# A change to a kernel

A Trainium2 kernel in raw Bass. Each change is traced through the code before it is run; then its result is given, and at the end why.

## The inputs

From the reference program:

~~~python
kernel_name = 'mk_decoder_preln_d1_seqx_r2_07b9dd'
~~~

The reference program's inputs, by name, type and shape:

~~~text
x: float32 [2, 2048, 512]
ctx_1024: float32 [2, 154, 512]
L0_attn_w_qkv: float32 [512, 1536]
L0_attn_proj_matrix: float32 [16, 32, 128]
L0_attn_w_out: float32 [512, 512]
L0_attn_b_out: float32 [512]
L0_xattn_Wq: float32 [512, 512]
L0_xattn_bq: float32 [512]
L0_xattn_Wk: float32 [512, 512]
L0_xattn_bk: float32 [512]
L0_xattn_Wv: float32 [512, 512]
L0_xattn_bv: float32 [512]
L0_xattn_Wo: float32 [512, 512]
L0_xattn_bo: float32 [512]
L0_ffn_router_w: float32 [512, 8]
L0_ffn_w_gate: float32 [8, 512, 256]
L0_ffn_w_up: float32 [8, 512, 256]
L0_ffn_w_down: float32 [8, 256, 512]
L0_ffn_ws_gate: float32 [512, 512]
L0_ffn_ws_up: float32 [512, 512]
L0_ffn_ws_down: float32 [512, 512]
~~~

## The kernel

This version passes the check below. Parts that the changes do not touch are left out, as marked.

~~~python
import itertools
from contextlib import ExitStack
import concourse.bass as bass
import numpy as np
from concourse import mybir
F32 = mybir.dt.float32
F32R = mybir.dt.float32r
BF16 = mybir.dt.bfloat16
ALU = mybir.AluOpType
ACT = mybir.ActivationFunctionType
AX = mybir.AxisListType
P = 128
HI, LO = 0, 1
PASSES = ((HI, HI), (HI, LO), (LO, HI))
D = 512
C = D // P
H = 16
HD = D // H
HG = P // HD
G = H // HG
F = 128
TB = 512
TT = TB // P
KEYS = 154
KREM = KEYS - P
KPAD = 32
CTXW = P + KPAD + P
# ... lines 28 to 30 left out
UNITS = E + 2
# ... lines 32 to 35 left out
QSLOTS = 8
# ... lines 37 to 44 left out
def x3_part(x3_dram, n):
    per = C * TB // X3_PART
    return x3_dram[n // per][:, n % per * X3_PART:(n % per + 1) * X3_PART]
def constants():
    ident = np.eye(P, dtype=np.float32)
# ... lines 50 to 56 stand in the diff
            spread[32 * quad[p] + g, g, p] = 1
    pick = (np.arange(P)[:, None] % HD == np.arange(E)).astype(np.float32)
# ... lines 59 to 65 stand in the diff
def decoder_kernel(nc, a, out):
    NB = a["x"].shape[0]
    BLK = a["x"].shape[1] // TB
    NBLK = NB * BLK
    x_blk = a["x"].rearrange("b (k t p) d -> (b k) p t d", t=TT, p=P)
    out_bat = out.rearrange("b (n p) d -> b p n d", p=P)
# ... lines 72 to 78 stand in the diff
    with ExitStack() as whole:
        ident = whole.enter_context(nc.sbuf_tensor("ident", [P, P], F32))
        half = whole.enter_context(nc.sbuf_tensor("half", [P, TT], F32))
        bk = whole.enter_context(nc.sbuf_tensor("bk", [P, C], F32))
        stage = whole.enter_context(nc.sbuf_tensor("stage", [P, 3 * C * D], F32))
        q_out = [whole.enter_context(nc.semaphore(f"q_out{n}")) for n in range(2)]
        xq_out = [whole.enter_context(nc.semaphore(f"xq_out{n}")) for n in range(2)]
        x2_out = [whole.enter_context(nc.semaphore(f"x2_out{n}")) for n in range(2)]
        x3_out = whole.enter_context(nc.semaphore("x3_out"))
        first = First()
        first.bk = bk
        with ExitStack() as places:
            def place(name, shape, dt=F32):
                return places.enter_context(nc.sbuf_tensor("first_" + name, shape, dt))
            place("skipped", [P, 2 * FT * D * 2])
            with nc.sbuf_tensor("first_keys", [P, H * (P + KPAD)], F32), nc.sbuf_tensor("first_ctx", [P, C, CTXW], F32) as ctx:
# ... lines 95 to 100 left out
        for name in ("ctx_in", "x_in", "const_in", "sum_set", "w_hi", "w_lo", "t_set"):
            first.sems[name] = whole.enter_context(nc.semaphore("first_" + name))
        with ExitStack() as linear:
            kv_w = linear.enter_context(nc.sbuf_tensor("kv_w", [P, NB, H, HD], F32))
            ks_w = linear.enter_context(nc.sbuf_tensor("ks_w", [P, NB, H, HD], F32))
            f_w = linear.enter_context(nc.sbuf_tensor("f_w", [3 * HD, H, F], F32R))
            qk3 = linear.enter_context(nc.sbuf_tensor("qk3", [3 * HD, H, TB], F32R))
            q_in = [linear.enter_context(nc.semaphore(f"li_q_in{g}")) for g in range(G)]
            with nc.sbuf_tensor("w_kv", [P, 2, 2, C, D], F32R) as w_kv:
                pass
            qp = linear.enter_context(nc.sbuf_tensor("qp", [P, QSLOTS, TB], F32))
            with nc.sbuf_tensor("qp_rest", [P, H - QSLOTS, TB], F32) as qp_rest:
                pass
            wq = linear.enter_context(nc.sbuf_tensor("wq", [P, 2, C, D], F32R))
# ... lines 115 to 123 stand in the diff
    def __init__(self):
        self.sems = {}
def a_rows(stage, f, row, half):
    at = (2 * row + half) * 2 * P
    return unit_slot(stage, f)[:, at:at + 2 * P]
def load_group(sp, q_dram, b, g, q3, landed):
    cols = slice(g * HG * TB, (g + 1) * HG * TB)
    for r, part in enumerate((HI, LO, HI)):
        sp.dma_start(q3[r * HD:(r + 1) * HD].bitcast(F32).rearrange("p h t -> p (h t)")[:, cols],
                     q_dram[b, part][:, cols]).then_inc(landed, 16)
def project(nc, a, NBLK, BLK, x_blk, q_dram, ident, f_w, k3, q_in, q_out, kv_w, ks_w, w_kv, first_heads, half,
            stage):
    NB = NBLK // BLK
    STEPS = G * TT
# ... lines 138 to 180 left out
    for key in itertools.chain(*LAST_STEPS):
# ... lines 182 to 184 left out
    JOBS = [(0, "T", t) for t in range(TT)]
# ... lines 186 to 190 left out
    for key in JOBS:
# ... lines 192 to 194 left out
    with ExitStack() as ctx:
        def sb(name, shape, dt=F32):
            return ctx.enter_context(nc.sbuf_tensor("pr_" + name, shape, dt))
        def sem(name):
            return ctx.enter_context(nc.semaphore("pr_" + name))
# ... lines 200 to 217 left out
        f_in, next_in, const_in, const_set = sem("f_in"), sem("next_in"), sem("const_in"), sem("const_set")
        zero_set = sem("zero_set")
# ... lines 220 to 225 left out
        def bank_of(key):
            return pj[POS[key] % BANKS]
# ... lines 228 to 237 left out
        with nc.Block() as block:
# ... lines 239 to 405 left out
                def norm(m, t):
                    dve.wait_ge(rstd_set, m + 1)
                    nc.vector.tensor_scalar(x[:, t], x[:, t], mv[:, t, 0:1], rstd[:, t:t + 1],
                                            ALU.subtract, ALU.mult).then_inc(xn_set, 1)
# ... lines 410 to 510 left out
            def _(pe):
                def bank_free(key):
                    n = POS[key] - BANKS
                    if n >= 0 and JOBS[n][1] == "V":
                        pe.wait_ge(act_read, ACT_AT[JOBS[n]])
                    elif n >= 0:
                        pe.wait_ge(dve_read, DVE_AT[JOBS[n]])
                def piece(key, lo, hi):
# ... lines 519 to 523 left out
                    for n in range(lo, hi):
# ... lines 525 to 534 left out
                        else:
                            c, (s, m) = n // 3, PASSES[n % 3]
                            g = key[2]
                            cols = slice(g * P, (g + 1) * P)
# ... lines 539 to 578 left out
                def kv(i, n):
# ... lines 580 to 584 left out
                    first, last = i % BLK == 0 and n == 0, i % BLK == BLK - 1 and t == TT - 1
# ... lines 586 to 617 left out
                            head(HG * (g - 1) + t)
                for t in range(TT):
# ... lines 620 to 637 stand in the diff
        m = {"XQ": i - 1, "ND": i + 1 if job[1] < G - 1 else i}.get(job[0], i)
        return m if 0 <= m < NBLK else None
    JOBS = []
    for i in range(-1, NBLK + 1):
        for s in range(SLOTS):
            for job in PLAN[s]:
                m = block_of(i, job)
                if job[0] != "ND" and m is not None and (len(job) == 2 or job[2] == 0):
                    JOBS.append((m, *job[:2]))
    POS = {key: n for n, key in enumerate(JOBS)}
    with ExitStack() as ctx:
        def sb(name, shape, dt=F32):
            return ctx.enter_context(nc.sbuf_tensor("li_" + name, shape, dt))
        def sem(name):
            return ctx.enter_context(nc.semaphore("li_" + name))
        wo = sb("wo", [P, 2, C, D], F32R)
# ... lines 654 to 661 stand in the diff
        den = sb("den", [P, 2, TB])
        xq = sb("xq", [P, 2, 2, TB], F32R)
# ... lines 664 to 668 left out
        pause = sb("pause", [P, 1])
        h_bank = [ctx.enter_context(nc.psum_tensor(f"li_h_bank{n}", [P, 512], F32)) for n in range(HBANKS)]
# ... lines 671 to 692 stand in the diff
            engine.wait_ge(num_full, n // HG + 1 if n < QSLOTS else (n + H - QSLOTS) // HG + 1)
        def turns(slot):
# ... lines 695 to 697 left out
        with nc.Block() as block:
            @block.sync
            def _(sp):
                def load_q(b, g):
                    sp.wait_ge(h_full, H * (b - 2) + HG * (g + 1))
                    if b == NBLK - 1 and g == 0:
                        for landed in q_out:
                            sp.wait_ge(landed, 16 * Q_DMAS * NBLK)
                    load_group(sp, q_dram, b, g, q3, q_in[g])
                def query_out(m, g):
# ... lines 708 to 720 stand in the diff
                        sp.wait_ge(o_taken, TT * (i + 1))
                        sp.dma_start(x1_dram[i], x[:].rearrange("p t d -> p (t d)")).then_inc(x1_out, 16)
                    if now and s == 7 and i + 1 < NBLK:
                        sp.wait_ge(x1_out, 16 * (i + 1))
                        sp.wait_ge(xn_set, TT * (i + 1))
                        sp.dma_start(x[:], x_blk[i + 1]).then_inc(x_in, 16)
                    if i == NBLK - 1 and s == 0:
                        sp.wait_ge(h_full, H * (NBLK - 1))
# ... lines 729 to 731 left out
                    if i == 0 and s == 7:
                        sp.wait_ge(wo_lo, 1)
                        sp.wait_ge(wq_lo, 1)
                        for n, name in enumerate(("WkT", "WvT", "WoT")):
                            sp.dma_start(staged(stage, n), a[name].rearrange("(c p) n -> p c n", p=P)).then_inc(next_in, 16)
                turns(slot)
                sp.wait_ge(next_in, 48)
                sp.wait_ge(scaled, 1)
                sp.wait_ge(x1_out, 16 * NBLK)
            @block.gpsimd
# ... lines 742 to 762 stand in the diff
                        pool.wait_ge(norm_hi, G * i + g + 1)
                        nc.gpsimd.tensor_tensor(u_att[:, LO, g], num[:, g], u_att[:, HI, g].bitcast(F32), ALU.subtract)\
                            .then_inc(norm_lo, 1)
# ... lines 766 to 772 left out
            def _(act):
                def take_num(b, g):
                    act.wait_ge(num_full, G * b + g + 1)
                    if b:
                        act.wait_ge(norm_lo, G * (b - 1) + g + 1)
                    nc.scalar.copy(num[:, g], p_num[:]).then_inc(num_taken, 1)
# ... lines 779 to 797 stand in the diff
                        act.wait_ge(xq_full, G * i)
                    elif t == 0:
                        for out in q_out:
                            act.wait_ge(out, 16 * Q_DMAS * NBLK)
                    act.wait_ge(t_full, TT * i + t + 1)
                    nc.scalar.copy(u_ln[:, HI, :, t * P:(t + 1) * P],
# ... lines 804 to 810 stand in the diff
                    nc.scalar.activation(xq[:, g % 2, HI], bank_of(m, "XQ", g)[:], ACT.Identity, bias=bq[:, g:g + 1])\
                        .then_inc(xq_hi, 1)
                def slot(i, s, ahead, now, behind):
                    if i == -1 and s == 0:
                        nc.scalar.copy(wo[:, HI], staged(stage, 1)).then_inc(wo_hi, 1)
                    for h in range(PER * s, PER * (s + 1) if ahead else 0):
# ... lines 817 to 824 stand in the diff
                            .then_inc(bent_set, 1)
                        act.wait_ge(bent_set, n + 1)
                        nc.scalar.activation(qp[:, n % QSLOTS], qp[:, n % QSLOTS], ACT.Exp, scale=-1.0)\
                            .then_inc(exp_set, 1)
                    if i == 0 and s == 3:
                        act.wait_ge(num_full, G)
                        nc.scalar.copy(wq[:, HI], staged(stage, 2)).then_inc(wq_hi, 1)
                    if now and s == 0:
# ... lines 833 to 855 stand in the diff
                    if (ahead or i == -1) and s == 7:
                        take_num(i + 1, 2)
                    if now and s == 7:
                        turned(i, 2)
                        turned(i, 3)
                turns(slot)
            @block.vector
            def _(dve):
# ... lines 864 to 874 stand in the diff
                    dve.wait_ge(o_full, n + 1)
                    nc.vector.tensor_tensor(x[:, t], x[:, t], bank_of(i, "O", t)[:], ALU.add).then_inc(o_taken, 1)
                    dve.wait_ge(o_taken, n + 1)
                    nc.vector.bn_stats(stats[:, t], x[:, t]).then_inc(stats_set, 1)
                    dve.wait_ge(stats_set, n + 1)
                    nc.vector.tensor_copy(pause[:], half[:, 0:1])
                    nc.vector.bn_aggr(mv[:, t], stats[:, t]).then_inc(aggr_set, 1)
                    dve.wait_ge(aggr_set, 2 * n + 1)
                    nc.vector.tensor_scalar(mv[:, t, 1:2], mv[:, t, 1:2], EPS, None, ALU.add).then_inc(aggr_set, 1)
                def norm(i, t):
                    n = TT * i + t
                    dve.wait_ge(rstd_set, n + 1)
                    if n >= 2:
                        dve.wait_ge(t_full, n - 1)
                    nc.vector.tensor_scalar(xn[:, t % 2], x[:, t], mv[:, t, 0:1], rstd[:, t:t + 1],
                                            ALU.subtract, ALU.mult).then_inc(xn_set, 1)
                def turned(i, t):
                    part = slice(t * P, (t + 1) * P)
                    dve.wait_ge(turn_hi, TT * i + t + 1)
                    nc.vector.tensor_tensor(u_ln[:, LO, :, part], bank_of(i, "T", t)[:].rearrange("p (c n) -> p c n", c=C),
                                            u_ln[:, HI, :, part].bitcast(F32), ALU.subtract).then_inc(turn_lo, 1)
# ... lines 896 to 900 left out
                def query(m, g):
                    dve.wait_ge(xq_hi, G * m + g + 1)
                    nc.vector.scalar_tensor_tensor(xq[:, g % 2, LO], bank_of(m, "XQ", g)[:], bq[:, g:g + 1],
                                                   xq[:, g % 2, HI].bitcast(F32), ALU.add, ALU.subtract)\
                        .then_inc(xq_taken, 1)
                def slot(i, s, ahead, now, behind):
# ... lines 907 to 922 stand in the diff
                    if s == 3 and behind:
# ... lines 924 to 943 stand in the diff
                            .then_inc(wo_lo, 1)
                    if i == 2 and s == 3:
                        dve.wait_ge(next_in, 48)
                        nc.vector.tensor_scalar(staged(stage, 0), staged(stage, 0), float(HD) ** -0.5, None, ALU.mult)\
                            .then_inc(scaled, 1)
                    if i == 0 and s == 3:
# ... lines 950 to 961 stand in the diff
                def bank_free(key):
                    n = POS[key] - BANKS
                    if n >= 0:
                        m, kind, index = JOBS[n]
                        pe.wait_ge(TAKEN[kind], 4 * m + index + 1)
                def head(b, h):
                    n = H * (b - 1) + h
                    if h % HG == 0:
                        pe.wait_ge(q_in[h // HG], 48 * (b + 1))
# ... lines 971 to 973 left out
                def attend_group(b, g):
# ... lines 975 to 980 left out
                    for j in range(HG):
                        mm = nc.tensor.matmul(p_den[j * HD:(j + 1) * HD, :], ks_w[:, b // BLK, HG * g + j], slot_of(j),
# ... lines 983 to 985 left out
                        pe.wait_ge(num_taken, n)
                    for j in range(HG):
# ... lines 988 to 1001 stand in the diff
                    if i == 0 and t == 0 and lo == 0:
                        pe.wait_ge(wo_lo, 1)
                    for n in range(lo, hi):
                        g, (s, m) = n // 3, PASSES[n % 3]
                        if t == 0 and n % 3 == 0:
                            pe.wait_ge(norm_lo, G * i + g + 1)
                        mm = nc.tensor.matmul(bank_of(i, "O", t)[:], u_att[:, s, g, t * P:(t + 1) * P], wo[:, m, g],
# ... lines 1009 to 1015 left out
                        mm = nc.tensor.transpose(bank_of(i, "T", t)[:, c * P:(c + 1) * P], xn[:, t % 2, c * P:(c + 1) * P],
                                                 ident[:])
                    mm.then_inc(t_full, 1)
                def queries(i, g, lo, hi):
# ... lines 1020 to 1027 left out
                        mm = nc.tensor.matmul(bank_of(i, "XQ", g)[:], wq[:, s, c, g * P:(g + 1) * P], u_ln[:, m, c],
                                              start=(n == 0), stop=(n == MM - 1))
                    if hi == MM:
                        mm.then_inc(xq_full, 1)
                def slot(i, s, ahead, now, behind):
                    for h in range(PER * s, PER * (s + 1) if ahead else 0):
                        head(i + 1, h)
                    for job in PLAN[s]:
# ... lines 1036 to 1042 stand in the diff
    if part == FT:
        return units[e][:, 2 * C * FE:UNIT]
    return units[e][:, 0:2 * C * FE].rearrange("p (c f n) -> p f c n", f=FT, n=P)[:, part]
def unit_slot(stage, part):
    return stage[:, part * X3_PART:(part + 1) * X3_PART]
def attend_cross(nc, a, NB, BLK, x1_dram, xq_dram, x2_dram, x3_dram, rec_dram, xq_out, x2_out, x3_out, ident, half, stage,
                 first):
    NBLK = NB * BLK
    N = G * NBLK
    QRING = 3
    K3 = 3 * HD
    KW = P + KPAD
    SU = HG + 1
    PIECES = [[(t, j) for j in range(3)] for t in range(TT)] + [[(t, 3) for t in range(3)], [(3, 3)]]
    MU = len(PIECES)
    SBANKS, TBANKS, BANKS = 3, 2, 2
    ON_ACT = (0, 3)
    ON_DVE = (1, 2, 4)
    O_LAG, T_LAG = 5, 6
    STEPS = range(-1, N + T_LAG)
# ... lines 1063 to 1070 left out
    JOBS = [("CK", 0, g) for g in range(G)] + [("CV", 0, n) for n in range(2)]
# ... lines 1072 to 1078 left out
    for key in JOBS:
        at = ACT_AT if key[0] in ("T", "R") else DVE_AT
        at[key] = len(at) + 1
    with ExitStack() as ctx:
        def sb(name, shape, dt=F32):
            return ctx.enter_context(nc.sbuf_tensor("cr_" + name, shape, dt))
        def sem(name):
            return ctx.enter_context(nc.semaphore("cr_" + name))
        wo = sb("wo", [P, 2, C, D], F32R)
        k_w = sb("k_w", [K3, NB, HG, G, KW], F32R)
        v_w = sb("v_w", [P, NB, D])
        v_rem = sb("v_rem", [P, NB, G, HG, HD])
        bias = sb("bias", [P, D])
# ... lines 1092 to 1103 stand in the diff
        bv = sb("bv", [P, D])
        den = sb("den", [P, 2, TT, H])
        top = sb("top", [P, 2, TT, HG])
        small = sb("small", [P, 2 * HG])
# ... lines 1108 to 1112 left out
        s_bank = [ctx.enter_context(nc.psum_tensor(f"cr_s_bank{n}", [P, 512], F32)) for n in range(SBANKS)]
        t_bank = [ctx.enter_context(nc.psum_tensor(f"cr_t_bank{n}", [P, 512], F32)) for n in range(TBANKS)]
        bank = [ctx.enter_context(nc.psum_tensor(f"cr_bank{n}", [P, 512], F32)) for n in range(BANKS)]
        p_num = ctx.enter_context(nc.psum_tensor("cr_p_num", [P, 512], F32))
        w_hi, w_lo, const_in, late_in, zero_set = sem("w_hi"), sem("w_lo"), sem("const_in"), sem("late_in"), sem("zero_set")
        next_in, ctx_in, bk_set = sem("next_in"), first.sems["ctx_in"], sem("bk_set")
        k_hi, v_set, k_in = sem("k_hi"), sem("v_set"), sem("k_in")
        x_in = [sem(f"x_in{n}") for n in range(2)]
        q_in = [sem(f"q_in{n}") for n in range(QRING)]
        filled, dve_read, act_read = sem("filled"), sem("dve_read"), sem("act_read")
# ... lines 1123 to 1129 stand in the diff
        rstd_set, xn_set = sem("rstd_set"), sem("xn_set")
        wk, wv, wo_raw = [staged(stage, n) for n in range(3)]
        K_COLS = 2 * G * KW
        rough = (num[:, 0].rearrange("p g t -> p (g t)"), stage[:, 2 * C * D:3 * C * D])
# ... lines 1134 to 1142 left out
        def bank_of(*key):
            return bank[POS[key] % BANKS]
# ... lines 1145 to 1153 left out
        with nc.Block() as block:
            @block.sync
            def _(sp):
                def load_q(n):
# ... lines 1158 to 1162 left out
                    src = xq_dram[n // G].rearrange("s (j d) (g t) -> s d g j t", j=HG, g=G)
# ... lines 1164 to 1184 left out
                def spread_rec(i):
                    sp.wait_ge(act_read, ACT_AT[("R", i)])
                    sp.dma_start(rec_dram[i], rec_row[:]).then_inc(row_out, 16)
                    sp.wait_ge(row_out, 16 * (i + 1))
                    if i:
                        sp.wait_ge(divided, TT * i)
                    rows = rec_dram[i].rearrange("(g j) t -> j g t", j=HG)
                    for j in range(HG):
                        sp.dma_start(rec[j * HD:(j + 1) * HD], rows[j:j + 1].broadcast_to([HD, G, TB])).then_inc(rec_in, 16)
# ... lines 1194 to 1208 left out
                        .then_inc(first.sems["const_in"], 16)
# ... lines 1210 to 1218 left out
                for n in STEPS:
# ... lines 1220 to 1231 left out
                    if live(n) and n % G == G - 1:
                        spread_rec(n // G)
                    if live(n - T_LAG) and (n - T_LAG) % TT == TT - 1:
# ... lines 1235 to 1242 stand in the diff
                    elif m >= TT:
                        pool.wait_ge(x_in[m % 2], 16 * (m // 2 - 1))
                    nc.gpsimd.tensor_tensor(x[:, m % TT], x[:, m % TT], bias[:], ALU.add).then_inc(xb_set, 1)
                def normalise(m):
                    i, cols = m // TT, tile_cols(m)
                    if m % TT == 0:
                        pool.wait_ge(num_taken, G * (i + 1))
                        pool.wait_ge(rec_in, 16 * HG * (i + 1))
                    nc.gpsimd.tensor_tensor(num[:, i % 2, :, cols], num[:, i % 2, :, cols], rec[:, :, cols], ALU.mult)\
                        .then_inc(divided, 1)
                def normalised_high(m):
                    i, cols = m // TT, tile_cols(m)
# ... lines 1255 to 1258 left out
                def normalised_low(m):
                    i, cols = m // TT, tile_cols(m)
# ... lines 1261 to 1267 left out
                def first_sums():
# ... lines 1269 to 1275 left out
                    nc.gpsimd.tensor_tensor(s2, s1, a11, ALU.subtract).then_inc(sum_set, 1)
                    pool.wait_ge(sum_set, 2)
                    nc.gpsimd.tensor_tensor(s4, a12, s2, ALU.subtract).then_inc(sum_set, 1)
                    nc.gpsimd.tensor_tensor(s3, a11, a21, ALU.subtract).then_inc(sum_set, 1)
                def first_low(js):
                    sources = first_sources()
                    for j in js:
                        pool.wait_ge(first.sems["w_hi"], j + 1)
                        nc.gpsimd.tensor_tensor(first.wg[:, 0, j, LO], sources[j], first.wg[:, 0, j, HI].bitcast(F32),
                                                ALU.subtract).then_inc(first.sems["w_lo"], 1)
# ... lines 1286 to 1291 stand in the diff
                        normalised_high(n - 4)
                        normalised_low(n - 4)
# ... lines 1294 to 1301 left out
            def _(act):
                def context(b, g):
                    if b == 0 and g == 0:
                        act.wait_ge(bk_set, 1)
                    act.wait_ge(filled, POS[("CK", b, g)] + 1)
                    nc.scalar.activation(k_nat[b][:, HI, g], bank_of("CK", b, g)[:, 0:KW], ACT.Identity,
# ... lines 1308 to 1320 stand in the diff
                    last.then_inc(s_read, 1)
                def turned_weights(n, j):
                    if n >= 2:
                        act.wait_ge(num_full, n - 1)
                    act.wait_ge(t_full, SU * n + j + 1)
                    nc.scalar.copy(ring[:, n % 2, j], t_bank[(SU * n + j) % TBANKS][:]).then_inc(t_act, 1)
                def rec_out(i):
                    act.wait_ge(filled, POS[("R", i)] + 1)
                    if i:
                        act.wait_ge(row_out, 16 * i)
                    nc.scalar.copy(rec_row[:], bank_of("R", i)[0:H, :]).then_inc(act_read, 1)
                def turned(m):
                    if m % TT == 0 and m:
                        act.wait_ge(x3_out, 16 * (m // TT))
                    act.wait_ge(filled, POS[("T", m)] + 1)
                    nc.scalar.copy(x3[:, :, tile_cols(m)], bank_of("T", m)[:].rearrange("p (c n) -> p c n", c=C))\
                        .then_inc(act_read, 1)
# ... lines 1338 to 1344 left out
                for n in range(-1, N):
                    ahead, now = live(n + 1), live(n)
# ... lines 1347 to 1390 left out
            def _(dve):
# ... lines 1392 to 1439 left out
                def add_out(m):
                    dve.wait_ge(xb_set, m + 1)
                    dve.wait_ge(filled, POS[("O", m)] + 1)
                    nc.vector.tensor_tensor(x[:, m % TT], x[:, m % TT], bank_of("O", m)[:], ALU.add).then_inc(dve_read, 1)
# ... lines 1444 to 1452 left out
                def norm(m):
                    t = m % TT
                    dve.wait_ge(rstd_set, m + 1)
                    if m >= 2:
                        dve.wait_ge(filled, POS[("T", m - 2)] + 1)
                    nc.vector.tensor_scalar(xn[:, m % 2], x[:, t], mv[:, t, 0:1], rstd[:, t:t + 1],
                                            ALU.subtract, ALU.mult).then_inc(xn_set, 1)
# ... lines 1460 to 1509 left out
                def divide(t):
                    cols, at = slice(t * P, (t + 1) * P), (NBLK - 1) % 2
# ... lines 1512 to 1516 left out
                def divided_low(t):
                    cols = slice(t * P, (t + 1) * P)
# ... lines 1519 to 1536 left out
            def _(pe):
                def bank_free(*key):
                    n = POS[key] - BANKS
                    if n >= 0 and JOBS[n] in ACT_AT:
                        pe.wait_ge(act_read, ACT_AT[JOBS[n]])
                    elif n >= 0:
                        pe.wait_ge(dve_read, DVE_AT[JOBS[n]])
# ... lines 1544 to 1557 left out
                def scores(n, v):
# ... lines 1559 to 1565 left out
                    for k, (t, j) in enumerate(PIECES[v]):
                        mm = nc.tensor.matmul(s_bank[at % SBANKS][:, k * KEYS:(k + 1) * KEYS],
                                              q3[:, n % QRING, j, t * P:(t + 1) * P],
                                              k_w[:, n // G // BLK, j, n % G, 0:KEYS],
                                              start=True, stop=True, skip_group_check=True)
                    mm.then_inc(s_full, 1)
                def turn_weights(n, j):
                    at = SU * n + j
                    if at >= TBANKS:
# ... lines 1575 to 1584 stand in the diff
                    i, g = n // G, n % G
                    if g == 0 and i % BLK == 0:
                        pe.wait_ge(v_set, 2 * (i // BLK + 1))
# ... lines 1588 to 1597 left out
                def rests(n):
# ... lines 1599 to 1608 left out
                        mm = nc.tensor.transpose(bank_of("R", i)[:, t * P:(t + 1) * P], rec_tok[:, t], ident[:])
                    mm.then_inc(filled, 1)
                def out_proj(m, lo, hi):
# ... lines 1612 to 1621 left out
                        mm = nc.tensor.matmul(bank_of("O", m)[:], u[:, s, g, tile_cols(m)], wo[:, w, g],
                                              start=(n == 0), stop=(n == 3 * G - 1))
# ... lines 1624 to 1629 left out
                        mm = nc.tensor.transpose(bank_of("T", m)[:, c * P:(c + 1) * P], xn[:, m % 2, c * P:(c + 1) * P],
                                                 ident[:])
# ... lines 1632 to 1636 left out
                for n in STEPS:
                    ahead, now, out = live(n + 1), live(n), live(n - O_LAG)
# ... lines 1639 to 1674 left out
def experts(nc, a, NB, BLK, x2_dram, x3_dram, w_dram, x2_out, x3_out, out_bat, ident,
            stage, first):
    HALVES = NB * BLK // 2
    STEPS = HALVES * UNITS
# ... lines 1679 to 1685 left out
    JOBS = [("LG", 0, 0), ("LG", 0, 1)]
# ... lines 1687 to 1696 left out
    with ExitStack() as ctx:
        def sb(name, shape, dt=F32):
            return ctx.enter_context(nc.sbuf_tensor("ex_" + name, shape, dt))
        def sem(name):
            return ctx.enter_context(nc.semaphore("ex_" + name))
# ... lines 1702 to 1728 left out
        x_in, const_in, sum_set, w_hi, w_lo, t_set = [first.sems[name] for name in ("x_in", "const_in", "sum_set", "w_hi",
                                                                                   "w_lo", "t_set")]
# ... lines 1731 to 1752 left out
        def bank_of(*key):
            return pd[POS[key] % 2]
        with nc.Block() as block:
# ... lines 1756 to 2155 left out
            def _(pe):
                def bank_free(*key):
                    if POS[key] >= 2:
                        pe.wait_ge(d_taken, POS[key] - 1)
# ... lines 2160 to 2234 left out
def kernel(**inputs):
    import concourse.bacc as bacc
    from concourse.bass_utils import run_bass_kernel_spmd
    f = {k.removeprefix("L0_"): np.asarray(v) for k, v in inputs.items()}
    proj = f["attn_proj_matrix"]
    features = np.zeros((P, G, HG, F), np.float32)
    for h in range(H):
        g, j = h // HG, h % HG
# ... lines 2243 to 2249 stand in the diff
    ups = list(f["ffn_w_up"]) + np.split(f["ffn_ws_up"], 2, axis=1)
    downs = list(f["ffn_w_down"]) + np.split(f["ffn_ws_down"], 2, axis=0)
    units = [np.concatenate([chunks(g), chunks(u), chunks(d)], 1) for g, u, d in zip(gates, ups, downs)]
    router = np.zeros((D, P), np.float32)
# ... lines 2254 to 2272 left out
~~~

## The check

Each version is built for the chip and then run in the instruction-level simulator with its race detector on. The run must end, and the outputs must be finite and agree with the reference within bounds. A version can fail by a data race, a semaphore race, a deadlock, NaN or inf, wrong values, a read of memory that it has not written, or a refusal by the build. The simulator fills memory that was never written with NaN and refuses most reads of bytes that still belong to an earlier tile.

## Change 1, to the kernel above

~~~diff
--- before.py
+++ after.py
@@ -50,7 +50,7 @@
     quad = np.arange(P) // HD
     key = np.arange(P) % HD
     mask = (quad[:, None] == np.arange(HG)).astype(np.float32)
-    mask_keys = (np.arange(P)[:, None] % HG == np.arange(HG)) * (np.arange(P) // HG < KREM)[:, None]
+    mask_keys = mask * (key < KREM)[:, None]
     spread = np.zeros((P, G, P), np.float32)
     for g in range(G):
         for p in range(P):
@@ -59,7 +59,7 @@
     lower = np.zeros((P, E, E), np.float32)
     for e in range(E):
         lower[:, e, :e] = 1
-    small = np.concatenate([mask, mask_keys], 1).astype(np.float32)
+    small = np.concatenate([mask, mask_keys], 1)
     return {
         "ident": ident, "small": small, "spread": spread.reshape(P, -1), "lower": lower.reshape(P, -1), "pick": pick,
     }
@@ -72,7 +72,7 @@
     x2_dram = nc.dram_tensor("x2_scratch", [NBLK, P, TT * D], F32).ap()
     q_dram = nc.dram_tensor("q_scratch", [NBLK, 2, HD, H * TB], F32).ap()
     x1_dram = nc.dram_tensor("x1_scratch", [NBLK, P, TT * D], F32).ap()
-    rec_dram = nc.dram_tensor("rec_scratch", [NBLK, H, TB], F32).ap()
+    rec_dram = nc.dram_tensor("rec_scratch", [2, NBLK, H, TB], F32).ap()
     xq_dram = nc.dram_tensor("xq_scratch", [NBLK, 2, P, C * TB], F32).ap()
     x3_dram = nc.dram_tensor("x3_scratch", [NBLK, P, C * TB], F32).ap()
     w_dram = nc.dram_tensor("w_scratch", [UNITS, FT, P, 7, 2, 2 * P], F32).ap()
@@ -115,9 +115,9 @@
             def first_heads(h):
                 return qp[:, h] if h < QSLOTS else qp_rest[:, h - QSLOTS]
             project(nc, a, NBLK, BLK, x_blk, q_dram, ident, f_w, qk3, q_in, q_out, kv_w, ks_w, w_kv, first_heads, half, stage)
-            attend_linear(nc, a, NBLK, BLK, x_blk, q_dram, x1_dram, xq_dram, ident, f_w, qk3, q_in, q_out, xq_out, kv_w, ks_w, qp,
+            attend_linear(nc, a, NBLK, BLK, x_blk, q_dram, x1_dram, xq_dram, rec_dram[0], ident, f_w, qk3, q_in, q_out, xq_out, kv_w, ks_w, qp,
                           first_heads, wq, half, stage, first)
-        attend_cross(nc, a, NB, BLK, x1_dram, xq_dram, x2_dram, x3_dram, rec_dram, xq_out, x2_out, x3_out, ident, half, stage,
+        attend_cross(nc, a, NB, BLK, x1_dram, xq_dram, x2_dram, x3_dram, rec_dram[1], xq_out, x2_out, x3_out, ident, half, stage,
                      first)
         experts(nc, a, NB, BLK, x2_dram, x3_dram, w_dram, x2_out, x3_out, out_bat, ident, stage, first)
 class First:
@@ -620,18 +620,18 @@
                     head(HG * (G - 1) + t)
                     piece((1, "KS"), HG * t, HG * (t + 1))
                 piece((1, "KV"), 0, length((1, "KV")))
-def attend_linear(nc, a, NBLK, BLK, x_blk, q_dram, x1_dram, xq_dram, ident, f_w, q3, q_in, q_out, xq_out, kv_w, ks_w, qp,
+def attend_linear(nc, a, NBLK, BLK, x_blk, q_dram, x1_dram, xq_dram, rec_dram, ident, f_w, q3, q_in, q_out, xq_out, kv_w, ks_w, qp,
                   first_heads, wq, half, stage, first):
     SLOTS, PER, HBANKS, BANKS = 8, 2, 3, 3
     MM = C * len(PASSES)
     PLAN = {
         0: [("ND", 3), ("XQ", 0, 0, 12)],
         1: [("XQ", 1, 0, 12)],
-        2: [("R", 0), ("R", 1), ("R", 2), ("R", 3), ("XQ", 2, 0, 12)],
-        3: [("ND", 0), ("O", 0, 0, 12)],
-        4: [("O", 1, 0, 12), ("O", 2, 0, 6)],
-        5: [("ND", 1), ("O", 2, 6, 12), ("O", 3, 0, 12)],
-        6: [("XQ", 3, 0, 12), ("T", 0), ("T", 1)],
+        2: [("XQ", 2, 0, 12)],
+        3: [("ND", 0), ("XQ", 3, 0, 12)],
+        4: [("O", 0, 0, 12), ("O", 1, 0, 6)],
+        5: [("ND", 1), ("O", 1, 6, 12), ("O", 2, 0, 12)],
+        6: [("O", 3, 0, 12), ("T", 0), ("T", 1)],
         7: [("ND", 2), ("T", 2), ("T", 3)],
     }
     def block_of(i, job):
@@ -654,8 +654,7 @@
         u_att = sb("u_att", [P, 2, C, TB], F32R)
         num = sb("num", [P, G, TB])
         u_ln = sb("u_ln", [P, 2, C, TB], F32R)
-        spread = sb("spread", [P, G, P], F32R)
-        rec = sb("rec", [P, 2, TB], F32R)
+        rec = sb("rec", [P, G, TB])
         bias = sb("bias", [P, D])
         x = sb("x", [P, TT, D])
         xn = sb("xn", [P, 2, D])
@@ -671,22 +670,21 @@
         bank = [ctx.enter_context(nc.psum_tensor(f"li_bank{n}", [P, 512], F32)) for n in range(BANKS)]
         p_num = ctx.enter_context(nc.psum_tensor("li_p_num", [P, 512], F32))
         p_den = ctx.enter_context(nc.psum_tensor("li_p_den", [P, 512], F32))
-        const_in, next_in, spread_set, scaled = sem("const_in"), sem("next_in"), sem("spread_set"), sem("scaled")
+        const_in, next_in, scaled = sem("const_in"), sem("next_in"), sem("scaled")
         wo_hi, wo_lo, wq_hi, wq_lo = sem("wo_hi"), sem("wo_lo"), sem("wq_hi"), sem("wq_lo")
         x_in, x1_out = sem("x_in"), sem("x1_out")
         h_full, bent_set, exp_set, qp_set = sem("h_full"), sem("bent_set"), sem("exp_set"), sem("qp_set")
         tiny_set = sem("tiny_set")
         den_full, den_set, recip_set = sem("den_full"), sem("den_set"), sem("recip_set")
-        rec_hi, rec_set = sem("rec_hi"), sem("rec_set")
+        row_out, rec_in = sem("row_out"), sem("rec_in")
         num_full, num_taken = sem("num_full"), sem("num_taken")
-        r_full, r_taken, norm_hi, norm_lo = sem("r_full"), sem("r_taken"), sem("norm_hi"), sem("norm_lo")
+        divided, norm_hi, norm_lo = sem("divided"), sem("norm_hi"), sem("norm_lo")
         o_full, o_taken, t_full, turn_hi, turn_lo = (sem("o_full"), sem("o_taken"), sem("t_full"), sem("turn_hi"),
                                                      sem("turn_lo"))
         xq_full, xq_hi, xq_taken = sem("xq_full"), sem("xq_hi"), sem("xq_taken")
         xb_set, stats_set, aggr_set = sem("xb_set"), sem("stats_set"), sem("aggr_set")
         rstd_set, xn_set = sem("rstd_set"), sem("xn_set")
-        TAKEN = {"XQ": xq_taken, "R": r_taken, "O": o_taken, "T": turn_lo}
-        spread_raw = den[:, 0].rearrange("p (g n) -> p g n", g=G)
+        TAKEN = {"XQ": xq_taken, "O": o_taken, "T": turn_lo}
         def bank_of(i, kind, n):
             return bank[POS[(i, kind, n)] % BANKS]
         def slot_free(engine, n):
@@ -708,13 +706,24 @@
                     sp.wait_ge(xq_taken, G * m + g + 1)
                     sp.dma_start(xq_dram[m].rearrange("s p n -> p s n")[:, :, g * TB:(g + 1) * TB],
                                  xq[:, g % 2].bitcast(F32)).then_inc(xq_out[g % 2], 16)
-                sp.dma_start(spread_raw.rearrange("p g n -> p (g n)"), a["spread"]).then_inc(const_in, 16)
                 sp.dma_start(bq[:], a["bqT"]).then_inc(const_in, 16)
                 sp.dma_start(bias[:], a["b_out"].broadcast_to([P, D])).then_inc(const_in, 16)
                 sp.dma_start(x[:], x_blk[0]).then_inc(x_in, 16)
+                def spread_rec(i):
+                    sp.wait_ge(recip_set, 2 * (i + 1))
+                    for j in range(HG):
+                        sp.dma_start(rec_dram[i, j * G:(j + 1) * G], den[j * HD:j * HD + G, 1]).then_inc(row_out, 16)
+                    sp.wait_ge(row_out, 16 * HG * (i + 1))
+                    if i:
+                        sp.wait_ge(divided, G * i)
+                    rows = rec_dram[i].rearrange("(j g) t -> j g t", j=HG)
+                    for j in range(HG):
+                        sp.dma_start(rec[j * HD:(j + 1) * HD], rows[j:j + 1].broadcast_to([HD, G, TB])).then_inc(rec_in, 16)
                 def slot(i, s, ahead, now, behind):
-                    if behind and s in (1, 2, 3, 7):
-                        query_out(i - 1, (1, 2, 3, 7).index(s))
+                    if now and s == 1:
+                        spread_rec(i)
+                    if behind and s in (1, 2, 3, 4):
+                        query_out(i - 1, s - 1)
                     if i >= 0 and i + 2 < NBLK and s in (2, 4, 6, 7):
                         load_q(i + 2, (2, 4, 6, 7).index(s))
                     if now and s == 6:
@@ -742,21 +751,12 @@
             def _(pool):
                 nc.gpsimd.memset(tiny[:], 1e-8).then_inc(tiny_set, 1)
                 pool.wait_ge(tiny_set, 1)
-                pool.wait_ge(const_in, 48)
+                pool.wait_ge(const_in, 32)
                 def add_bias(i, t):
                     if t == 0:
                         pool.wait_ge(x_in, 16 * (i + 1))
                     nc.gpsimd.tensor_tensor(x[:, t], x[:, t], bias[:], ALU.add).then_inc(xb_set, 1)
-                def reciprocal_low(i, n):
-                    cols = slice(n * TB // 2, (n + 1) * TB // 2)
-                    pool.wait_ge(rec_hi, 2 * i + n + 1)
-                    nc.gpsimd.tensor_tensor(rec[:, LO, cols], den[:, 1, cols], rec[:, HI, cols].bitcast(F32),
-                                            ALU.subtract).then_inc(rec_set, 1)
                 for i in range(NBLK):
-                    if i == 0:
-                        pool.wait_ge(spread_set, 1)
-                    reciprocal_low(i, 0)
-                    reciprocal_low(i, 1)
                     add_bias(i, 0)
                     add_bias(i, 1)
                     for g in range(G):
@@ -779,19 +779,14 @@
                 def take_den(i):
                     if i == 0:
                         act.wait_ge(tiny_set, 1)
-                        act.wait_ge(spread_set, 1)
                     act.wait_ge(den_full, G * (i + 1))
                     if i:
-                        act.wait_ge(rec_set, 2 * i)
+                        act.wait_ge(recip_set, 2 * i)
                     nc.scalar.activation(den[:, 0], p_den[:], ACT.Identity, bias=tiny[:]).then_inc(den_set, 1)
-                def reciprocal_high(i, n):
-                    cols = slice(n * TB // 2, (n + 1) * TB // 2)
-                    act.wait_ge(recip_set, 2 * i + n + 1)
-                    nc.scalar.copy(rec[:, HI, cols], den[:, 1, cols]).then_inc(rec_hi, 1)
                 def normalised(i, g):
                     if g == 0:
                         act.wait_ge(o_full, TT * i) if i else None
-                    act.wait_ge(r_taken, G * i + g + 1)
+                    act.wait_ge(divided, G * i + g + 1)
                     nc.scalar.copy(u_att[:, HI, g], num[:, g]).then_inc(norm_hi, 1)
                 def turned(i, t):
                     if t == 0 and i:
@@ -804,7 +799,7 @@
                                    bank_of(i, "T", t)[:].rearrange("p (c n) -> p c n", c=C)).then_inc(turn_hi, 1)
                 def query(m, g):
                     if m == 0 and g == 0:
-                        act.wait_ge(const_in, 48)
+                        act.wait_ge(const_in, 32)
                     if m or g >= 2:
                         act.wait_ge(xq_out[g % 2], 16 * (2 * m + g // 2))
                     act.wait_ge(xq_full, G * m + g + 1)
@@ -817,8 +812,6 @@
                         n = H * i + h
                         if now and s == 0 and h == 1:
                             take_den(i)
-                        if now and s == 1 and h == PER + 1:
-                            reciprocal_high(i, 1)
                         slot_free(act, n)
                         act.wait_ge(h_full, n + 1)
                         nc.scalar.activation(qp[:, n % QSLOTS], h_bank[n % HBANKS][:], ACT.Relu, scale=-1.0)\
@@ -833,23 +826,19 @@
                         if not ahead:
                             take_den(i)
                         take_num(i, G - 1)
-                    if now and s == 0:
-                        reciprocal_high(i, 0)
                     if behind and s == 0:
                         query(i - 1, 0)
-                    if now and s == 1 and not ahead:
-                        reciprocal_high(i, 1)
                     if behind and s == 1:
                         query(i - 1, 1)
-                    if now and s == 2:
+                    if behind and s == 2:
+                        query(i - 1, 2)
+                    if behind and s == 3:
+                        query(i - 1, 3)
+                    if now and s == 3:
                         for g in range(G):
                             normalised(i, g)
-                    if behind and s == 2:
-                        query(i - 1, 2)
                     if (ahead or i == -1) and s in (3, 5):
                         take_num(i + 1, (s - 3) // 2)
-                    if behind and s == 6:
-                        query(i - 1, 3)
                     if now and s == 6:
                         turned(i, 0)
                         turned(i, 1)
@@ -864,11 +853,13 @@
                 def reciprocal(i, n):
                     cols = slice(n * TB // 2, (n + 1) * TB // 2)
                     dve.wait_ge(den_set, i + 1)
+                    if i:
+                        dve.wait_ge(row_out, 16 * HG * i)
                     nc.vector.reciprocal(den[:, 1, cols], den[:, 0, cols]).then_inc(recip_set, 1)
                 def normalise(i, g):
                     dve.wait_ge(num_taken, G * i + g + 1)
-                    dve.wait_ge(r_full, G * i + g + 1)
-                    nc.vector.tensor_tensor(num[:, g], num[:, g], bank_of(i, "R", g)[:], ALU.mult).then_inc(r_taken, 1)
+                    dve.wait_ge(rec_in, 16 * HG * (i + 1))
+                    nc.vector.tensor_tensor(num[:, g], num[:, g], rec[:, g], ALU.mult).then_inc(divided, 1)
                 def add_out(i, t):
                     n = TT * i + t
                     dve.wait_ge(xb_set, n + 1)
@@ -907,16 +898,13 @@
                     first, second = [(lambda h=h: head(i + 1, h)) if ahead else (lambda: None)
                                      for h in range(PER * s, PER * (s + 1))]
                     if i == -1 and s == SLOTS - 1:
-                        dve.wait_ge(const_in, 48)
-                        nc.vector.tensor_copy(spread[:], spread_raw).then_inc(spread_set, 1)
+                        dve.wait_ge(const_in, 32)
                     if s == 1 and now:
                         reciprocal(i, 1)
                     if s == 6 and now:
-                        add_out(i, 3)
+                        add_out(i, 2)
                     if s == 2 and behind:
                         query(i - 1, 1)
-                    if s == 2 and now:
-                        normalise(i, 0)
                     first()
                     if s == 1 and behind:
                         query(i - 1, 0)
@@ -924,20 +912,24 @@
                         query(i - 1, 2)
                     if s == 0 and now:
                         reciprocal(i, 0)
-                    if s == 2 and now:
+                    if s == 3 and now:
+                        normalise(i, 0)
                         normalise(i, 1)
+                    if s == 4 and behind:
+                        query(i - 1, 3)
+                    if s == 6 and now:
+                        norm(i, 1)
+                    second()
+                    if s == 3 and now:
                         normalise(i, 2)
+                        normalise(i, 3)
                     if s == 4 and now:
                         add_out(i, 0)
+                    if s == 5 and now:
+                        add_out(i, 1)
+                        norm(i, 0)
                     if s == 6 and now:
                         norm(i, 2)
-                    if s == 6 and behind:
-                        query(i - 1, 3)
-                    second()
-                    if s == 2 and now:
-                        normalise(i, 3)
-                    if s == 6 and now:
-                        norm(i, 3)
                     if i == -1 and s == 0:
                         dve.wait_ge(wo_hi, 1)
                         nc.vector.tensor_tensor(wo[:, LO], staged(stage, 1), wo[:, HI].bitcast(F32), ALU.subtract)\
@@ -950,12 +942,14 @@
                         dve.wait_ge(wq_hi, 1)
                         nc.vector.tensor_tensor(wq[:, LO], staged(stage, 2), wq[:, HI].bitcast(F32), ALU.subtract)\
                             .then_inc(wq_lo, 1)
-                    if s in (4, 5) and now:
-                        add_out(i, s - 3)
-                        norm(i, s - 4)
-                    if s in (6, 7) and now:
-                        turned(i, 2 * s - 12)
-                        turned(i, 2 * s - 11)
+                    if s == 6 and now:
+                        add_out(i, 3)
+                        turned(i, 0)
+                        turned(i, 1)
+                        norm(i, 3)
+                    if s == 7 and now:
+                        turned(i, 2)
+                        turned(i, 3)
                 turns(slot)
             @block.tensor
             def _(pe):
@@ -988,14 +982,6 @@
                         mm = nc.tensor.matmul(p_num[j * HD:(j + 1) * HD, :], kv_w[:, b // BLK, HG * g + j], slot_of(j),
                                               start=True, stop=True, skip_group_check=True)
                     mm.then_inc(num_full, 1)
-                def spread_out(i, g):
-                    bank_free((i, "R", g))
-                    if g == 0:
-                        pe.wait_ge(rec_set, 2 * (i + 1))
-                    for s in (HI, LO):
-                        mm = nc.tensor.matmul(bank_of(i, "R", g)[:], spread[:, g], rec[:, s], start=(s == HI),
-                                              stop=(s == LO))
-                    mm.then_inc(r_full, 1)
                 def out_proj(i, t, lo, hi):
                     if lo == 0:
                         bank_free((i, "O", t))
@@ -1036,7 +1022,7 @@
                         m = block_of(i, job)
                         if m is None:
                             continue
-                        {"XQ": queries, "ND": attend_group, "R": spread_out, "O": out_proj, "T": transposes}[job[0]](
+                        {"XQ": queries, "ND": attend_group, "O": out_proj, "T": transposes}[job[0]](
                             m, *job[1:])
                 turns(slot)
 def unit_part(units, e, part):
@@ -1092,12 +1078,13 @@
         xn = sb("xn", [P, 2, D])
         q3 = sb("q3", [K3, QRING, HG, TB], F32R)
         u = sb("u", [P, 2, C, TB], F32R)
-        prob = sb("prob", [P, 2, TT, KW, HG])
+        prob = sb("prob", [P, 2, TT, HG, KEYS])
         ring = sb("ring", [P, 2, SU, TB])
         num = sb("num", [P, 2, G, TB])
         x = sb("x", [P, TT, D])
         x3 = sb("x3", [P, C, TB])
         rec = sb("rec", [P, G, TB])
+        rest_w = sb("rests", [P, TT, HG, KPAD])
         rec_tok = sb("rec_tok", [P, TT, P])
         rec_row = sb("rec_row", [H, TB])
         ctx_t = sb("ctx_t", [P, C, CTXW])
@@ -1123,7 +1110,7 @@
         s_full, top_set, s_read = sem("s_full"), sem("top_set"), sem("s_read")
         t_full, t_act, t_dve = sem("t_full"), sem("t_act"), sem("t_dve")
         num_full, num_taken = sem("num_full"), sem("num_taken")
-        rec_set, row_out, rec_in = sem("rec_set"), sem("row_out"), sem("rec_in")
+        rec_set, row_out, rec_in, rests_set = sem("rec_set"), sem("row_out"), sem("rec_in"), sem("rests_set")
         divided, norm_hi, norm_lo = sem("divided"), sem("norm_hi"), sem("norm_lo")
         last_divided, last_hi, last_lo = sem("last_divided"), sem("last_hi"), sem("last_lo")
         xb_set, moment_set = sem("xb_set"), sem("moment_set")
@@ -1235,8 +1222,17 @@
                         store_x3((n - T_LAG) // TT)
             @block.gpsimd
             def _(pool):
-                nc.gpsimd.memset(prob[:], 0.0).then_inc(zero_set, 1)
+                for landed in xq_out:
+                    pool.wait_ge(landed, 16 * NB * BLK * G // 2)
+                nc.gpsimd.memset(rest_w[:], 0.0).then_inc(zero_set, 1)
                 nc.gpsimd.memset(rec_tok[:], 0.0).then_inc(zero_set, 1)
+                def place_rests(n):
+                    if n == 0:
+                        pool.wait_ge(zero_set, 1)
+                    else:
+                        pool.wait_ge(t_full, SU * n)
+                    pool.wait_ge(s_read, MU * (n + 1))
+                    nc.gpsimd.tensor_copy(rest_w[:, :, :, 0:KREM], prob[:, n % 2, :, :, P:KEYS]).then_inc(rests_set, 1)
                 def add_bias(m):
                     if m == 0:
                         pool.wait_ge(late_in, 32)
@@ -1286,6 +1282,7 @@
                 for n in range(N):
                     if live(n - T_LAG):
                         reciprocal_std(n - T_LAG)
+                    place_rests(n)
                     if live(n - 4):
                         normalise(n - 4)
                         add_bias(n - 4)
@@ -1308,13 +1305,11 @@
                                          bias=bk[:, g:g + 1]).then_inc(k_hi, 1)
                 def weights(n, v):
                     i, g = n // G, n % G
-                    if n == 0 and v == 0:
-                        act.wait_ge(zero_set, 1)
                     if n >= 2 and v == 0:
                         act.wait_ge(t_full, SU * (n - 1))
                     act.wait_ge(top_set, MU * n + v + 1)
                     for at, (t, j) in enumerate(PIECES[v]):
-                        last = nc.scalar.activation(prob[:, n % 2, t, 0:KEYS, j],
+                        last = nc.scalar.activation(prob[:, n % 2, t, j, 0:KEYS],
                                                     s_bank[(MU * n + v) % SBANKS][:, at * KEYS:(at + 1) * KEYS], ACT.Exp,
                                                     bias=top[:, n % 2, t, j:j + 1],
                                                     accum_out=den[:, i % 2, t, g * HG + j:g * HG + j + 1])
@@ -1575,10 +1570,12 @@
                         pe.wait_ge(*t_taken((at - TBANKS) // SU, (at - TBANKS) % SU))
                     if j == 0:
                         pe.wait_ge(s_read, MU * n + TT)
-                    elif j >= HG - 1:
+                    elif j == HG - 1:
                         pe.wait_ge(s_read, MU * (n + 1))
+                    elif j == HG:
+                        pe.wait_ge(rests_set, n + 1)
                     for t in range(TT):
-                        src = prob[:, n % 2, t, 0:P, j] if j < HG else prob[:, n % 2, t, P:KW].rearrange("p k j -> p (k j)")
+                        src = prob[:, n % 2, t, j, 0:P] if j < HG else rest_w[:, t].rearrange("p j k -> p (j k)")
                         mm = nc.tensor.transpose(t_bank[at % TBANKS][:, t * P:(t + 1) * P], src, ident[:])
                     mm.then_inc(t_full, 1)
                 def heads(n):
@@ -2243,7 +2240,7 @@
         features[j * HD:(j + 1) * HD, g, j] = proj[h]
     ctx = f["ctx_1024"].transpose(0, 2, 1)
     rest = np.concatenate([ctx[:, :, P:], np.repeat(ctx[:, :, -1:], KPAD - KREM, 2)], 2)
-    ctx_t = np.concatenate([ctx[:, :, :P], rest, np.repeat(rest, HG, 2)], 2)
+    ctx_t = np.concatenate([ctx[:, :, :P], rest, rest, rest, rest, rest], 2)
     def chunks(w):
         return w.reshape(-1, P, w.shape[1]).transpose(1, 0, 2).reshape(P, -1)
     gates = list(f["ffn_w_gate"]) + np.split(f["ffn_ws_gate"], 2, axis=1)
~~~

### Trace

1. Hunks in order.
- `mask_keys` and `small`: the row order of the key mask becomes quadrant-major.
- `rec_dram`: a leading 2, with half 0 to `attend_linear` and half 1 to `attend_cross`.
- Linear `PLAN`: R jobs go, XQ3 moves to slot 3, O jobs move later.
- Linear SBUF: `spread` goes, `rec` becomes [P,G,TB] fp32. Semaphores `row_out`, `rec_in`, `divided` arrive.
- SP gains `spread_rec`; `query_out` uses slots 1 to 4; `const_in` totals 32.
- Pool and ACT lose the reciprocal split. DVE gets the `row_out` wait, a `rec`-based `normalise` and a new slot order. PE loses `spread_out`.
- Cross: `prob` becomes [P,2,TT,HG,KEYS]; new `rest_w`, `rests_set`, `place_rests`, `xq_out` waits; transposes read the new layout.
- Host `ctx_t`: remainder columns tiled instead of repeated.

2. Linear reciprocal values. The old selector was `spread[32 * quad[p] + g, g, p] = 1`, so partition 32j+d took denominator row 32j+g. The new DMA sends `den[j*HD:j*HD+G, 1]` (rows 32j..32j+3) to DRAM rows 4j..4j+3. "(j g) t -> j g t" then gives `rec[32j+d, g]` row 4j+g, the same value. Each side holds 4x512 elements on the way out and 32x4x512 on the way back.

3. Does anything order `den[:,1]`? Block 0: recip_set reaches 2, SP issues four DMAs, row_out reaches 64. Block 1's reciprocals wait `row_out, 16 * HG * i` = 64. The wait asks for the sum of all four transfers, and block 1's transfers need recip_set 4, which lies behind that wait. No increment can fill early. `den[:,0]` is rewritten only after recip_set 2i.

4. `rec` and DRAM. Reads of rec_dram[i] follow row_out 64(i+1). Overwriting `rec` waits `divided, G * i`; DVE reads after rec_in 64(i+1). Block i+1's increments sit behind divided 4(i+1), hence behind that DVE wait. The last block's DMAs are complete before its normalise.

5. Removed waits. `spread_set` guarded the alias `spread_raw` in den; the alias is gone. `take_den`'s `rec_set` guarded the reader of the reciprocal, now covered by row_out, while recip_set covers den[:,0]. `const_in` now has two DMAs, 32, in all three waits printed.

6. Banks with BANKS=3. A middle trip: XQ0..XQ3, O0..O3, T0..T3 take banks 0,1,2,0,1,2,0,1,2,0,1,2, relative. `bank_free` waits for the job three earlier. O0 needs XQ1 (DVE slot 2), O1 needs XQ2 (slot 3), O2 needs XQ3 (slot 4). O3 needs O0 (slot 4), T0 needs O1 (slot 5), T1 needs O2 (start of slot 6). T2 needs O3 and T3 needs T0, both at the end of slot 6. Next XQ0 needs T1. In the first trip XQ is absent and the eight jobs take positions 0 to 7; XQ0 at 8 waits T1 at 5. ACT finishes before DVE's counter in XQ and T, so no bank is shared in time.

7. Can DVE slot 6 deadlock? Order: add_out 2, head 12, norm 1, head 13, norm 2, add_out 3, turned 0, turned 1, norm 3. norm 2 waits t_full 4i+1: PE T0 needs norm 0 (slot 5) and O1 taken. add_out 3 needs O3, issued before T0. turned 1 needs T1, with norm 1 and O2 done. norm 3 waits t_full 4i+2, then T2 and T3 follow. PE's head 15 needs h_bank of head 12, done. Each dependency points backwards.

8. Slot 3. ACT does its heads, then query 3, which needs xq_out[1] from SP's query_out(m,1) in slot 2 and PE's XQ3, which comes after ND0. Then `normalised` waits `divided`. DVE gets there after head 6 and query 2; its second head needs only ACT's earlier exp. SP's `spread_rec` in slot 1 needs DVE slot 1 only. The final trip i=NBLK has queries in slots 0 to 4 with stores in slots 1 to 4. No cycle.

9. Cross values. Transposed remainder rows are now 32j+k. `mask_keys` selects quad==j and key<26. ctx columns are 128 + 32 + 4x32 = 288 = CTXW, tiled j-major. All three agree. Padding columns 26..31 are zero from the memset.

10. `rest_w` and `prob` order. Pool reads prob after s_read 6(n+1). It overwrites rest_w after t_full 5n, when n-1's fifth transpose is done. PE's j=4 waits rests_set n+1. ACT reuses prob at n>=2 after t_full 5(n-1), which includes the transpose that waited for Pool's copy of n-2. For n=0, zero_set 1 orders memset before copy; the Trainium skill's GPSIMD reference warns that consecutive Pool instructions are no barrier between cores, and this wait closes that. The copy is SBUF to SBUF with three free dims, legal on Pool.

11. Can Pool's new wait close a cycle? `reciprocal_std(n-6)` precedes place_rests(n), and place_rests needs softmax n and turn n-1. The out projection lags by 5 and is fed by Pool's n-4 work. The PE and ACT step bodies are partly left out, but the lags leave a step or more.

12. Bytes still in flight at the stage change. Offsets after `whole`: linear tensors take 81920; wo, u_att, num, u_ln reach 139264; rec 147456, bias 149504, x 157696, xn 161792, den 165888, so xq is 165888..174080. Cross `rest_w` begins at 173312, over the tail of xq, whose stores may still be reading. Is that ordered? Pool waits each xq_out for 16·NBLK·4/2 = 32·NBLK, and each receives two DMAs of 16 per block. Exact. Cross rec (165120..173312) is also over xq, but its DMA descends from rests_set through scores to R, hence from this wait.

13. Early linear writes over project's outgoing buffers: u_ln, guarded by q_out, does not move. The new rec at 139264..147456 covers only bytes that old spread, rec and bias already wrote early. den grows 2048 B into old xq; project's layout is left out, so nothing is concluded.

14. Space. Cross, with NB=2: wo 16384, k_w 20480, v_w and v_rem 8192, bias 2048, xn 4096, q3 24576, u 16384, prob 19712, ring 20480, num 16384, x, x3 and rec 24576, rests 2048, rec_tok 2048, rec_row 2048, ctx_t 4608, bv 2048, den, top and small 672: 186784. Whole adds 25120, giving 211904 of about 208 KiB usable. About 900 B remain for five unseen lines, which by the names used include mv and rstd; these are small. Linear totals about 199200. Places for `first` past the skipped wo are left out; those that land before prob (95456 before u ends is not exceeded by any shift) do not move.

15. Correcting step 14's last clause: u ends at 92160, and nothing in cross before that offset moves; ring to rec move down 768 B, rec_tok and later up 1280 B. Overlap of unseen prefetch buffers with these cannot be decided.

16. Weighing. No fault follows from the printed lines. The riskiest new access is the rest_w memset over xq's in-flight source, closed by `pool.wait_ge(landed, 16 * NB * BLK * G // 2)`. Residual doubt is SBUF space and unseen prefetch overlays. A pass is the forecast.

Verdict before the run: it passes the check (chance of passing: 82 in 100).

### Result

The version passed the check. It also gave the right result on a Trainium2 chip.

## Why change 1 passed

A near version failed with a data race:

~~~text
RaceCondition: Single-core race (core 0)
WRITE(cr_rests) without proper synchronization with prior op READ(li_xq) that updates xq_out0 to 256, but this WRITE only waited on xq_out0 >= 240. The prior op is SDMA packets on HWDGE queue of SP (qSPDynamicHW) engines 0,1,2,3,4,5,6,7,8,9,10,11,12,13,14,15 (#548 on engine 0).
Prior Instruction I-6048 :  SP DMACopy wait:S[li_xq_taken]>=31 out=[dt.float32@xq_scratch_set+3671040:[[2048, 128], [262144, 2], [1, 512]]] in=[dt.float32@li_xq_set:[[2048, 128], [512, 2], [1, 512]]] queue=qSPDynamicHW mode=Copy oob_is_err=True cce_op=AluOpType.bypass single_packet=False ant_dge_precooked=True  update:S[xq_out0]+=16
[cut]
~~~

From that version to this one:

~~~diff
--- before.py
+++ after.py
@@ -1084,7 +1084,7 @@
         x = sb("x", [P, TT, D])
         x3 = sb("x3", [P, C, TB])
+        rec = sb("rec", [P, G, TB])
         rest_w = sb("rests", [P, TT, HG, KPAD])
         rec_tok = sb("rec_tok", [P, TT, P])
-        rec = sb("rec", [P, G, TB])
         rec_row = sb("rec_row", [H, TB])
         ctx_t = sb("ctx_t", [P, C, CTXW])
@@ -1223,4 +1223,6 @@
             @block.gpsimd
             def _(pool):
+                for landed in xq_out:
+                    pool.wait_ge(landed, 16 * NB * BLK * G // 2)
                 nc.gpsimd.memset(rest_w[:], 0.0).then_inc(zero_set, 1)
                 nc.gpsimd.memset(rec_tok[:], 0.0).then_inc(zero_set, 1)
~~~

The easiest place to break is the stage change. By the trace's layout (NB=2), `xq` holds bytes 165888 to 174080. `rest_w` begins at 173312, over the last 768 bytes of `xq`, while SP's stores to `xq_dram` may still read them.

The line that holds is `pool.wait_ge(landed, 16 * NB * BLK * G // 2)`, run for both `xq_out` semaphores before the memset. Each gets two stores of 16 per block, so the target is 32 per block. The message's final 256 gives 8 blocks. Nothing short of every store meets that count.

The near version lacks the loop and names `WRITE(cr_rests)` against `READ(li_xq)`. Its `xq_taken>=31` is m=7, g=2, the last store on `xq_out0`. The write was ordered only after 240, likely inherited from ACT's `16 * (2 * m + g // 2)` for that query. There `rests` stood before `rec`, at 165120 to 167168, over the half that this store reads.

The reorder moves `rests` onto the other half but does not clear `xq`, so the wait is what closes it. The reorder without the wait is not run. The deciding rule comes from the message and the DMA page of the Trainium skill: only the full completion count shows that a DMA is done with its bytes.

The trace in hindsight. Step 12 decided it: it found the overlap and recounted the wait as 32 per block, 256 for 8 blocks, exactly the value in the message. Step 14 has one false aside, "95456 before u ends"; `u` ends at 92160, as step 15 corrects. Step 13 says that den "grows 2048 B into old xq", which is false: `den` keeps its 4096 bytes and moves up by 2048, from 159744 to 161792, so its last 2048 bytes cover the start of the old `xq`. The other sums recount: 186784 for the cross stage, 211904 with the outer tensors, about 900 left of about 212,800.

The pass settles the doubt about space for the five unseen lines and, for the simulator's run, the possible overlays of prefetch buffers in steps 13 to 15. Those steps and step 11, on the step bodies of PE and ACT, rested partly on left-out lines. The chip's right result is one run and does not prove every timing.

To carry over. When a change adds or moves a buffer in a stage that reuses SBUF, compute its byte range against the earlier stage's DMA sources. It is enough that its first writer waits for the full final count of every semaphore that those DMAs raise, or descends from such a wait.
